# A change to a kernel

A Trainium2 kernel in raw Bass. Each change is traced through the code before it is run; then its result is given, and at the end why.

## The kernel

This version passes the check below. Parts that the changes do not touch are left out, as marked.

~~~python
from contextlib import ExitStack
import concourse.bass as bass
from concourse import mybir
F32 = mybir.dt.float32
F32R = mybir.dt.float32r
U32 = mybir.dt.uint32
I32 = mybir.dt.int32
ALU = mybir.AluOpType
ACT = mybir.ActivationFunctionType
AX = mybir.AxisListType
P = 128
EPS = 1e-5
def build(nc, x, ctx_t, w_attn, wr, br, w1, b1_t, w2, b2, out):
    B, S, D = x.shape
    H, DH = 8, D // 8
    E, HID = w1.shape[0], w1.shape[2]
    TT = S // P
    NT = B * TT
    HC = HID // P
    PAIRS = H // 2
    UNITS = TT * TT
    HQ = H * P
# ... lines 23 to 33 stand in the diff
        def ps(name, shape, dt=F32):
            return stack.enter_context(nc.psum_tensor(name, shape, dt))
        def sem(name):
            return stack.enter_context(nc.semaphore(name))
        ident = sb("ident", [P, P])
        neg_ident = sb("neg_ident", [P, P], F32R)
        iota8_u = sb("iota8_u", [P, E], U32)
        neg_half = sb("neg_half", [P, NT])
        minus_one = sb("minus_one", [P, NT])
# ... lines 43 to 53 left out
        x_all = sb("x_all", [P, NT, D])
        ctxT = sb("ctxT", [P, B, S])
        ln1_stats = sb("ln1_stats", [P, NT, 6])
        ln1_mv = sb("ln1_mv", [P, NT, 2])
        ln1_var = sb("ln1_var", [P, NT])
        ln1_rstd = sb("ln1_rstd", [P, NT])
        ln1_neg = sb("ln1_neg", [P, NT])
        ln1_off = sb("ln1_off", [P, NT])
        xn = sb("xn", [P, 3, TT, D])
        xnT = sb("xnT", [P, S])
        q_parts = sb("q_parts", [P, 2, S], F32R)
        k_parts = sb("k_parts", [P, 2, S], F32R)
        k_stack = sb("k_stack", [P, 2, PAIRS, S], F32R)
        q_stack = sb("q_stack", [P, 2, PAIRS, 2, S], F32R)
        v_pad = sb("v_pad", [P, 4, TT, H, 32])
        q_scratch = nc.dram_tensor("q_scratch", (2, P, 2, S), F32, kind="Internal").ap()
        k_scratch = nc.dram_tensor("k_scratch", (2, 2, P, 2, S), F32, kind="Internal").ap()
        shift_m = sb("shift_m", [P, 2, P], F32R)
        e_sb = sb("e_sb", [P, UNITS, HQ])
        half_sum = sb("half_sum", [P, HQ // 2])
        quarter_sum = sb("quarter_sum", [P, HQ // 4])
# ... lines 75 to 81 stand in the diff
        ln2_mv = sb("ln2_mv", [P, TT, 2])
        ln2_var = sb("ln2_var", [P, TT])
        ln2_rstd = sb("ln2_rstd", [P, TT])
        ln2_neg = sb("ln2_neg", [P, TT])
        ln2_off = sb("ln2_off", [P, TT])
        x1n = sb("x1n", [P, TT, D])
        x1T_hi = sb("x1T_hi", [P, 2, S], F32R)
        x1T_lo = sb("x1T_lo", [P, 2, S], F32R)
# ... lines 90 to 99 left out
        gatesT = sb("gatesT", [E, S])
        hT = sb("hT", [P, 2, HC, S])
# ... lines 102 to 104 left out
        h_ps = ps("h_ps", [P, HC * S])
        y_ps = ps("y_ps", [P, 2, BANK])
        misc_ps = ps("misc_ps", [P, BANK])
# ... lines 108 to 116 left out
        ln1_step, ln1_var_made, ln1_rstd_made, ln1_off_step, ln1_off_made, xn_made = (
            sem("ln1_step"), sem("ln1_var_made"), sem("ln1_rstd_made"), sem("ln1_off_step"), sem("ln1_off_made"),
            sem("xn_made"))
        xnT_done, xnT_taken = sem("xnT_done"), sem("xnT_taken")
        q_done, q_hi_made, q_lo_made = sem("q_done"), sem("q_hi_made"), sem("q_lo_made")
        k_done, k_hi_made, k_lo_made = sem("k_done"), sem("k_hi_made"), sem("k_lo_made")
        q_spilled, k_spilled, k_spilled2 = sem("q_spilled"), sem("k_spilled"), sem("k_spilled2")
        k_stack_in, q_stack_in = [sem("k_stack_in0"), sem("k_stack_in1")], [sem("q_stack_in0"), sem("q_stack_in1")]
        v_done, v_taken = sem("v_done"), sem("v_taken")
# ... lines 126 to 129 left out
        av_done, heads_taken, wo_done, x1_made = (
            sem("av_done"), sem("heads_taken"), sem("wo_done"), sem("x1_made"))
        ln2_step, ln2_var_made, ln2_neg_made, ln2_rstd_made, ln2_off_made, x1n_made = (
            sem("ln2_step"), sem("ln2_var_made"), sem("ln2_neg_made"), sem("ln2_rstd_made"), sem("ln2_off_made"),
            sem("x1n_made"))
        x1T_done, x1T_hi_made, x1T_lo_made = sem("x1T_done"), sem("x1T_hi_made"), sem("x1T_lo_made")
        logits_done, logits_made, router_step, gap_made, gap_exp_made, gates_made = (
            sem("logits_done"), sem("logits_made"), sem("router_step"), sem("gap_made"), sem("gap_exp_made"),
            sem("gates_made"))
        gatesT_done, gatesT_taken, b2_done, b2_added = (
            sem("gatesT_done"), sem("gatesT_taken"), sem("b2_done"), sem("b2_added"))
        h_done, relu_made, y_done, gated = sem("h_done"), sem("relu_made"), sem("y_done"), sem("gated")
        stored = [sem("stored0"), sem("stored1")]
        ROUTER_STEPS = 7
        def wait(eng, semaphore, n):
            if n > 0:
# ... lines 146 to 160 stand in the diff
            def spill_k(b):
                sp.wait_ge(k_hi_made, b + 1)
                sp.wait_ge(k_lo_made, b + 1)
                for part, spilled in enumerate((k_spilled, k_spilled2)):
                    src = k_parts[:, part, :].bitcast(F32).unsqueeze(1).to_broadcast([P, 2, S])
                    sp.dma_start(k_scratch[b % 2, part], src).then_inc(spilled, 16)
            def spill_q(b):
                sp.wait_ge(q_hi_made, b + 1)
                sp.wait_ge(q_lo_made, b + 1)
                sp.dma_start(q_scratch[b % 2], q_parts[:].bitcast(F32)).then_inc(q_spilled, 16)
            def load_k_stack(b):
                sp.wait_ge(k_spilled, 16 * (b + 1))
                sp.wait_ge(k_spilled2, 16 * (b + 1))
                wait(sp, scores_done, UNITS * (b - 1))
                for copy in range(2):
                    src = k_scratch[b % 2, copy].rearrange("(j r) c s -> (r c) j s", r=2 * DH)
                    sp.dma_start(k_stack[64 * copy:64 * copy + 64, b % 2, :, :].bitcast(F32),
                                 src).then_inc(k_stack_in[b % 2], 16)
            def load_q_stack(b):
                sp.wait_ge(q_spilled, 16 * (b + 1))
                wait(sp, scores_done, UNITS * (b - 1))
                if b < 2:
                    sp.wait_ge(q_zeroed[b], 1)
                src = q_scratch[b % 2].rearrange("(j o d) c s -> o (d c) j s", o=2, d=DH)
                for copy in range(2):
                    for odd in range(2):
                        row = 64 * copy + 32 * odd
                        sp.dma_start(q_stack[row:row + 32, b % 2, :, odd, :].bitcast(F32),
                                     src[odd]).then_inc(q_stack_in[b % 2], 16)
# ... lines 190 to 212 stand in the diff
            spill_k(0)
            spill_q(0)
            load_k_stack(0)
            load_q_stack(0)
            spill_k(1)
            spill_q(1)
# ... lines 219 to 282 stand in the diff
                                          w_qkvo[:, 2, :], start=True, stop=True)
                mm.then_inc(v_done, 1)
            def scores(b, u):
                n, kt, qt = UNITS * b + u, u // TT, u % TT
# ... lines 287 to 289 left out
                wait(pe, exp_made, n - 1)
                for j in range(PAIRS):
                    mm = nc.tensor.matmul(
                        score_ps[:, u % 2, 2 * j * P:(2 * j + 2) * P], k_stack[:, b % 2, j, kt * P:(kt + 1) * P],
                        q_stack[:, b % 2, j, :, qt * P:(qt + 1) * P], start=(j % 2 == 0), stop=True,
                        skip_group_check=True)
                mm.then_inc(scores_done, 1)
            def subtract_max(b, u):
                pe.wait_ge(max_made, UNITS * b + u + 1)
                m4 = shift_m[:, u % 2, :].unsqueeze(1).to_broadcast([P, BANK // P, P])
                for half in range(2):
                    mm = nc.tensor.matmul(score_ps[:, u % 2, half * BANK:(half + 1) * BANK], neg_ident[:], m4,
                                          start=False, stop=True, skip_group_check=True)
                mm.then_inc(shifted, 1)
            def attend_values(b):
                pe.wait_ge(attn_made, UNITS * (b + 1))
                pe.wait_ge(v_taken, min(b + 3, B))
                wait(pe, gatesT_taken, b)
                for odd in range(2):
                    for kt in range(TT):
# ... lines 310 to 316 stand in the diff
                pe.wait_ge(heads_taken, b + 1)
                for t in range(TT):
                    mm = nc.tensor.matmul(misc_ps[:, t * P:(t + 1) * P], headsT[:, t * P:(t + 1) * P],
                                          w_qkvo[:, 3, :], start=True, stop=True)
                mm.then_inc(wo_done, 1)
            def transpose_gates(b):
                pe.wait_ge(gates_made, b + 1)
                pe.wait_ge(v_taken, min(b + 4, B))
# ... lines 325 to 345 stand in the diff
                if roomy(j):
                    pe.wait_ge(exp_made, UNITS * B)
                    pe.wait_ge(relu_made, j - 1 if roomy(j - 1) else j)
                else:
                    wait(pe, relu_made, j)
                for c in range(HC):
                    for k, (w, xt) in enumerate(((w1_lo, x1T_hi), (w1_hi, x1T_lo), (w1_hi, x1T_hi))):
# ... lines 353 to 360 stand in the diff
                wait(pe, gated, j - 1)
                for t in range(TT):
                    for c in range(HC):
# ... lines 364 to 413 stand in the diff
                act.wait_ge(done, b + 1)
                nc.scalar.activation(dst, src, ACT.Copy).then_inc(made, 1)
            def normalise(dst, src, off, rstd, t):
                return nc.scalar.activation(dst, src, ACT.Identity, bias=off[:, t:t + 1], scale=rstd[:, t:t + 1])
            def make_xn(b):
                act.wait_ge(ln1_off_made, 1 if b == 2 else 2)
                wait(act, xnT_done, b - 2)
                for t in range(TT * b, TT * b + TT):
                    op = normalise(xn[:, b % 3, t - TT * b, :], x_all[:, t, :], ln1_off, ln1_rstd, t)
                op.then_inc(xn_made, 1)
            def make_x1n(b):
                act.wait_ge(ln2_off_made, b + 1)
                wait(act, x1T_done, b)
# ... lines 427 to 445 stand in the diff
                wait(act, av_done, b - 3)
                if b == 0:
                    act.wait_ge(v_zeroed, 1)
                dst = v_pad[:, b % 4].rearrange("p k (j o) (a d) -> p (k j) (o a) d", o=2, d=DH)[:, :, 0:4:3, :]
                take(dst, misc_ps[:, S:2 * S].rearrange("p (n o d) -> p n o d", o=2, d=DH), v_done, b, v_taken)
            def exponentiate(b, u):
                n = UNITS * b + u
                act.wait_ge(shifted, n + 1)
                wait(act, attn_made, n - 3)
                nc.scalar.activation(e_sb[:, u, :], score_ps[:, u % 2, :], ACT.Exp, scale=SCALE).then_inc(exp_made, 1)
            def invert_sum(b, u):
                n = UNITS * b + u
                act.wait_ge(sum_made, n + 1)
                nc.scalar.activation(log_sum[:, u, :], e_sum[:, u, :], ACT.Ln).then_inc(log_made, 1)
                act.wait_ge(log_made, n + 1)
                nc.scalar.activation(e_rcp[:, u, :], log_sum[:, u, :], ACT.Exp, scale=-1.0).then_inc(rcp_made, 1)
            def take_heads(b):
                wait(act, wo_done, b)
                take(headsT[:], misc_ps[:, 0:S], av_done, b, heads_taken)
            def take_gatesT(b):
                wait(act, b2_done, b)
                take(gatesT[:], misc_ps[0:E, 0:S], gatesT_done, b, gatesT_taken)
# ... lines 468 to 475 stand in the diff
                    op = nc.scalar.activation(hT[:, j % 2, c, :], hidden(j)[:, c * S:(c + 1) * S], ACT.Relu,
                                              bias=b1_sb[:, e * HC + c:e * HC + c + 1])
                op.then_inc(relu_made, 1)
            def split_w1(e):
# ... lines 480 to 521 stand in the diff
            act.dma_start(x_all[:, TT:2 * TT, :], x_rows[:, TT:2 * TT, :]).then_inc(x1_in, 16)
            act.dma_start(ctxT[:, 1, :], ctx_t[1]).then_inc(ctx_in[1], 16)
            act.dma_start(ctxT[:, 2, :], ctx_t[2]).then_inc(ctx_in[2], 16)
            act.dma_start(x_all[:, 2 * TT:NT, :], x_rows[:, 2 * TT:NT, :]).then_inc(x_in, 16)
            act.dma_start(wr_sb[:], wr).then_inc(small_in, 16)
# ... lines 527 to 544 stand in the diff
                for t in range(lo, hi):
                    op = nc.vector.bn_stats(ln1_stats[:, t, :], x_all[:, t, :])
                op.then_inc(ln1_step, 1)
                dve.wait_ge(ln1_step, 2 * at + 1)
                for t in range(lo, hi):
                    op = nc.vector.bn_aggr(ln1_mv[:, t, :], ln1_stats[:, t, :])
                op.then_inc(ln1_step, 1)
                dve.wait_ge(ln1_step, 2 * at + 2)
                nc.vector.tensor_scalar(ln1_var[:, lo:hi], ln1_mv[:, lo:hi, 1], EPS, None, ALU.add).then_inc(ln1_var_made, 1)
            def ln1_end(b, at):
                dve.wait_ge(ln1_rstd_made, at + 1)
                for t in range(TT * b, TT * b + TT):
                    op = nc.vector.tensor_scalar(xn[:, b % 3, t - TT * b, :], x_all[:, t, :], ln1_mv[:, t, 0:1], ln1_rstd[:, t:t + 1],
                                                 ALU.subtract, ALU.mult)
                op.then_inc(xn_made, 1)
# ... lines 560 to 565 stand in the diff
            def ln2(b):
                dve.wait_ge(x1_made, b + 1)
# ... lines 568 to 570 left out
                dve.wait_ge(ln2_step, 2 * b + 1)
                for t in range(TT):
# ... lines 573 to 579 stand in the diff
                dve.wait_ge(hi_made, b + 1)
                nc.vector.tensor_tensor(dst, misc_ps[:, half * S:(half + 1) * S], hi.bitcast(F32), ALU.subtract).then_inc(made, 1)
            def q_lo(b):
                low_part(q_parts[:, 1, :], 0, q_parts[:, 0, :], q_hi_made, b, q_lo_made)
            def k_lo(b):
                wait(dve, k_spilled2, 16 * b)
                low_part(k_parts[:, 1, :], 1, k_parts[:, 0, :], k_hi_made, b, k_lo_made)
            def x1T_low(b):
                wait(dve, h_done, E * (b - 1))
                low_part(x1T_lo[:, b % 2, :], 1, x1T_hi[:, b % 2, :], x1T_hi_made, b, x1T_lo_made)
            def head_max(b, u):
                dve.wait_ge(scores_done, UNITS * b + u + 1)
                nc.vector.tensor_reduce(shift_m[:, u % 2, :], score_ps[:, u % 2, :].rearrange("p (h q) -> p q h", h=H),
                                        AX.X, ALU.max).then_inc(max_made, 1)
            def normalize(b, u):
# ... lines 595 to 609 stand in the diff
                at = ROUTER_STEPS * b
                dve.wait_ge(logits_made, b + 1)
# ... lines 612 to 614 left out
                dve.wait_ge(router_step, at + 1)
# ... lines 616 to 619 left out
                dve.wait_ge(router_step, at + 2)
# ... lines 621 to 623 left out
            def make_gates(b):
                at = ROUTER_STEPS * b + 3
                dve.wait_ge(gap_exp_made, b + 1)
                nc.vector.tensor_scalar(gap_exp1[:], gap_exp[:], 1.0, None, ALU.add).then_inc(router_step, 1)
                dve.wait_ge(router_step, at + 1)
                nc.vector.reciprocal(gate_of[:, 0, :], gap_exp1[:]).then_inc(router_step, 1)
                dve.wait_ge(router_step, at + 2)
                nc.vector.tensor_tensor(gate_of[:, 1, :], gate_of[:, 0, :], gap_exp[:], ALU.mult).then_inc(router_step, 1)
                dve.wait_ge(router_step, at + 3)
                nc.vector.tensor_tensor(gated_onehot[:], onehot[:], gate_of[:].unsqueeze(3).to_broadcast([P, 2, TT, E]),
# ... lines 634 to 641 stand in the diff
                    dve.wait_ge(gates_made, b + 1)
                if e == B2_AFTER + 1:
                    dve.wait_ge(b2_added, b + 1)
                if e == E - 1:
                    wait(dve, stored[b % 2], 16 * (b // 2))
# ... lines 647 to 653 left out
            def add_b2(b):
                dve.wait_ge(b2_done, b + 1)
# ... lines 656 to 688 stand in the diff
            ln1_end(0, 0)
            k_lo(0)
            q_lo(0)
            dve.wait_ge(ident_made, 1)
            nc.vector.tensor_scalar(neg_ident[:], ident[:], -1.0, None, ALU.mult).then_inc(neg_ident_made, 1)
            dve.wait_ge(x1_in, 16)
            ln1(TT, 2 * TT, 1)
            ln1_end(1, 1)
            k_lo(1)
            nc.vector.memset(v_pad[:], 0.0).then_inc(v_zeroed, 1)
# ... lines 699 to 713 stand in the diff
                pool.wait_ge(ln1_var_made, at + 1)
                nc.gpsimd.tensor_tensor(ln1_rstd[:, lo:hi], ln1_var[:, lo:hi], neg_half[:, lo:hi],
                                        ALU.pow).then_inc(ln1_rstd_made, 1)
            def ln1_rest(lo, hi, at):
                ln1_rstd_of(lo, hi, at)
                nc.gpsimd.tensor_tensor(ln1_neg[:, lo:hi], ln1_mv[:, lo:hi, 0], minus_one[:, lo:hi],
                                        ALU.mult).then_inc(ln1_off_step, 1)
                pool.wait_ge(ln1_off_step, at - 1)
                pool.wait_ge(ln1_rstd_made, at + 1)
                nc.gpsimd.tensor_tensor(ln1_off[:, lo:hi], ln1_neg[:, lo:hi], ln1_rstd[:, lo:hi],
                                        ALU.mult).then_inc(ln1_off_made, 1)
            def head_sum(b, u):
                n = UNITS * b + u
# ... lines 727 to 735 left out
            def ln2_end(b):
                pool.wait_ge(ln2_var_made, b + 1)
                wait(pool, x1n_made, b)
# ... lines 739 to 741 left out
                nc.gpsimd.tensor_tensor(ln2_off[:], ln2_neg[:], ln2_rstd[:], ALU.mult).then_inc(ln2_off_made, 1)
            def split_w1(e):
# ... lines 744 to 757 stand in the diff
            pool.wait_ge(ident_zeroed, 1)
            nc.gpsimd.affine_select(out=ident[:], in_=ident[:], compare_op=ALU.not_equal, fill=1.0, base=0,
                                    pattern=[[-1, P]], channel_multiplier=1).then_inc(ident_made, 1)
            pool.wait_ge(neg_half_made, 2)
            ln1_rstd_of(0, TT, 0)
            ln1_rstd_of(TT, 2 * TT, 1)
# ... lines 764 to 772 stand in the diff
    import concourse.bacc as bacc
    from concourse.bass_utils import run_bass_kernel_spmd
    E, HID = L0_ffn_b1.shape
# ... lines 776 to 798 left out
~~~

## The check

Each version is built for the chip and then run in the instruction-level simulator with its race detector on. The run must end, and the outputs must be finite and agree with the reference within bounds. A version can fail by a data race, a semaphore race, a deadlock, NaN or inf, wrong values, a read of memory that it has not written, or a refusal by the build. The simulator fills memory that was never written with NaN and refuses most reads of bytes that still belong to an earlier tile. The race detector takes semaphore waits and drains, with what follows from them, as order. Queue order serves between TensorE's matmuls and transposes, except in the row-tile case below; on another engine it does not order a compute instruction's write after an earlier compute instruction's read, whatever the distance. It also counts as data races, when nothing orders them, two engines on one PSUM bank and 32-partition quadrant, reads included; two matmuls from different row tiles of one tiling mode into one bank and quadrant; and two Pool instructions in which different Q7 cores both read or both write the same 16 partitions, the cores being counted from each operand's start partition. A wait on an engine's compute instruction covers its earlier compute instructions. Most reads of SBUF or PSUM bytes last written under another tensor's name are refused, padding included.

## Change 1, to the kernel above

~~~diff
--- before.py
+++ after.py
@@ -23,11 +23,8 @@
     BANK = 512
     SCALE = float(DH) ** -0.5
     assert D == P and S == 256 and UNITS == 4 and HC == 2 and E == 8
-    SLOTS = 2 * UNITS
-    UP_AT, DOWN_AT, ACC_AT = SLOTS + 6, SLOTS + 7, SLOTS + 8
+    PERIODS = B + 5
     B2_AFTER = 2
-    TURNS = SLOTS * B + ACC_AT
-    SPLIT_AT = 2
     with ExitStack() as stack:
         def sb(name, shape, dt=F32):
             return stack.enter_context(nc.sbuf_tensor(name, shape, dt))
@@ -75,7 +72,7 @@
         e_sum = sb("e_sum", [P, UNITS, P])
         log_sum = sb("log_sum", [P, UNITS, P])
         e_rcp = sb("e_rcp", [P, UNITS, P])
-        attn = sb("attn", [P, TT, H, S])
+        attn = sb("attn", [P, 2, TT, H, S])
         headsT = sb("headsT", [P, S])
         x1 = sb("x1", [P, TT, D])
         ln2_stats = sb("ln2_stats", [P, TT, 6])
@@ -146,15 +143,10 @@
                 eng.wait_ge(semaphore, n)
         def there(b):
             return 0 <= b < B
-        def expert_at(m, at):
-            return m - at if 0 <= m - at < E * B else None
         def roomy(j):
-            return j + UP_AT >= SLOTS * B
+            return j >= E * (B - 1) - 2
         def hidden(j):
             return score_ps[:, 0, 0:HC * S] if roomy(j) and j % 2 else h_ps[:]
-        def roles(m):
-            i, s = divmod(m, SLOTS)
-            return i, s, i - 1, i - 2, i + 2
         block = stack.enter_context(nc.Block())
         @block.sync
         def _(sp):
@@ -190,23 +182,19 @@
             def store(b):
                 sp.wait_ge(gated, E * (b + 1))
                 sp.dma_start(out[b].rearrange("(t p) d -> p t d", p=P), y_out[:, b % 2]).then_inc(stored[b % 2], 16)
-            def turn(m):
-                i, s, f, g, coming = roles(m)
-                if m == 0:
+            def period(i):
+                if i == 2:
                     sp.dma_start(w1_sb[:], w1.rearrange("e d h -> d e h")).then_inc(w1_in, 16)
-                if m == 6:
+                if there(i - 5):
+                    store(i - 5)
+                if 2 <= i - 1 < B:
+                    spill_q(i - 1)
+                    load_q_stack(i - 1)
+                if i == 2:
                     sp.dma_start(w2_sb[:], w2.rearrange("e (c p) d -> p (e c) d", p=P)).then_inc(w2_in, 16)
-                if coming < B:
-                    if s == 3:
-                        spill_k(coming)
-                    elif s == 4:
-                        load_k_stack(coming)
-                    elif s == 6:
-                        spill_q(coming)
-                    elif s == 7:
-                        load_q_stack(coming)
-                if s == 7 and there(g):
-                    store(g)
+                if i < B:
+                    spill_k(i)
+                    load_k_stack(i)
             x_rows = x.rearrange("b (t p) d -> p (b t) d", p=P)
             sp.dma_start(x_all[:, 0:TT, :], x_rows[:, 0:TT, :]).then_inc(x0_in, 16)
             sp.dma_start(ctxT[:, 0, :], ctx_t[0]).then_inc(ctx_in[0], 16)
@@ -219,64 +207,56 @@
             load_k_stack(1)
             load_q_stack(1)
             sp.dma_start(ctxT[:, 3:B, :], ctx_t[3:B].rearrange("b d s -> d b s")).then_inc(ctx_rest_in, 16)
-            for m in range(TURNS):
-                turn(m)
+            for i in range(2, PERIODS):
+                period(i)
             for k in range(2):
                 sp.wait_ge(stored[k], 16 * len(range(k, B, 2)))
         @block.tensor
         def _(pe):
-            def project_k(b, f):
+            def project_k(b):
                 pe.wait_ge(ctx_in[b] if b < 3 else ctx_rest_in, 16)
                 if b == 1:
-                    pe.wait_ge(q_hi_made, 1)
                     pe.wait_ge(q_lo_made, 1)
-                if b > 1:
-                    pe.wait_ge(v_taken, b)
-                    wait(pe, heads_taken, f + 1)
+                elif b == 2:
+                    pe.wait_ge(v_taken, 2)
+                elif b > 2:
+                    pe.wait_ge(x1_made, b - 2)
                 nc.tensor.matmul(misc_ps[:, S:2 * S], w_qkvo[:, 1, :], ctxT[:, b, :], start=True, stop=True).then_inc(k_done, 1)
-            def transpose_tokens(b, f, g):
-                if there(b):
-                    pe.wait_ge(xn_made, b + 1)
-                    pe.wait_ge(k_hi_made, b + 1)
+            def transpose_xn(b):
+                pe.wait_ge(xn_made, b + 1)
+                if b >= 4:
+                    pe.wait_ge(b2_added, b - 3)
+                else:
                     pe.wait_ge(k_lo_made, b + 1)
-                if there(f):
-                    pe.wait_ge(x1_made, f + 1)
-                    pe.wait_ge(x1n_made, f + 1)
-                if there(g):
-                    pe.wait_ge(b2_added, g + 1)
-                if there(b):
-                    for t in range(TT):
-                        mm = nc.tensor.transpose(misc_ps[:, t * P:(t + 1) * P], xn[:, b % 3, t, :], ident[:])
-                    mm.then_inc(xnT_done, 1)
-                if there(f):
-                    for t in range(TT):
-                        mm = nc.tensor.transpose(misc_ps[:, S + t * P:S + (t + 1) * P], x1n[:, t, :], ident[:])
-                    mm.then_inc(x1T_done, 1)
+                for t in range(TT):
+                    mm = nc.tensor.transpose(misc_ps[:, t * P:(t + 1) * P], xn[:, b % 3, t, :], ident[:])
+                mm.then_inc(xnT_done, 1)
+            def transpose_x1n(b):
+                pe.wait_ge(x1n_made, b + 1)
+                if there(b + 3):
+                    pe.wait_ge(xnT_taken, b + 4)
+                else:
+                    pe.wait_ge(b2_added, b)
+                for t in range(TT):
+                    mm = nc.tensor.transpose(misc_ps[:, S + t * P:S + (t + 1) * P], x1n[:, t, :], ident[:])
+                mm.then_inc(x1T_done, 1)
             def project_q(b):
                 pe.wait_ge(xnT_taken, b + 1)
+                wait(pe, logits_made, b - 2)
                 nc.tensor.matmul(misc_ps[:, 0:S], w_qkvo[:, 0, :], xnT[:], start=True, stop=True).then_inc(q_done, 1)
             def route(b):
                 if b == 0:
                     pe.wait_ge(wr_hi_made, 1)
                     pe.wait_ge(wr_lo_made, 1)
+                pe.wait_ge(x1T_lo_made, b + 1)
                 for t in range(TT):
                     tok = slice(t * P, (t + 1) * P)
                     for k, (xt, w) in enumerate(((x1T_hi, wr_lo), (x1T_lo, wr_hi), (x1T_hi, wr_hi))):
                         mm = nc.tensor.matmul(misc_ps[:, S + t * E:S + (t + 1) * E], xt[:, b % 2, tok], w[:],
                                               start=(k == 0), stop=(k == 2), skip_group_check=True)
                 mm.then_inc(logits_done, 1)
-            def project_q_and_route(b, f):
-                if there(f):
-                    pe.wait_ge(x1T_hi_made, f + 1)
-                    pe.wait_ge(x1T_lo_made, f + 1)
-                if there(b):
-                    project_q(b)
-                if there(f):
-                    route(f)
-            def project_v(b, f):
-                pe.wait_ge(q_hi_made, max(b + 1, 2))
+            def project_v(b):
                 pe.wait_ge(q_lo_made, max(b + 1, 2))
-                wait(pe, logits_made, f + 1)
                 wait(pe, v_taken, b)
                 for t in range(TT):
                     mm = nc.tensor.matmul(misc_ps[:, S + t * P:S + (t + 1) * P], ctxT[:, b, t * P:(t + 1) * P],
@@ -310,7 +290,7 @@
                         for g in range(PAIRS):
                             h = 2 * g + odd
                             mm = nc.tensor.matmul(misc_ps[32 * g:32 * g + 32, 0:S], v_pad[:, b % 4, kt, h, :],
-                                                  attn[:, kt, h, :], start=(odd == 0 and kt == 0),
+                                                  attn[:, b % 2, kt, h, :], start=(odd == 0 and kt == 0),
                                                   stop=(odd == 1 and kt == TT - 1))
                 mm.then_inc(av_done, 1)
             def project_out(b):
@@ -325,21 +305,20 @@
                 for t in range(TT):
                     mm = nc.tensor.transpose(misc_ps[0:E, t * P:(t + 1) * P], gates[:, b % 2, t, :], ident[:])
                 mm.then_inc(gatesT_done, 1)
-            def gated_b2(b, f, coming):
+            def gated_b2(b):
                 pe.wait_ge(gatesT_taken, b + 1)
-                if there(f):
-                    pe.wait_ge(x1_made, f + 1)
-                if there(coming):
-                    pe.wait_ge(k_hi_made, coming + 1)
-                    pe.wait_ge(k_lo_made, coming + 1)
+                if there(b + 4):
+                    pe.wait_ge(k_lo_made, b + 5)
+                elif there(b + 1):
+                    pe.wait_ge(x1_made, b + 2)
                 for t in range(TT):
                     mm = nc.tensor.matmul(misc_ps[:, t * P:(t + 1) * P], gatesT[:, t * P:(t + 1) * P], b2_sb[:],
                                           start=True, stop=True)
                 mm.then_inc(b2_done, 1)
-            def expert_up(j):
-                b, e = divmod(j, E)
-                pe.wait_ge(x1T_hi_made, b + 1)
-                pe.wait_ge(x1T_lo_made, b + 1)
+            def expert_up(b, e):
+                j = E * b + e
+                if e == 0:
+                    pe.wait_ge(x1T_lo_made, b + 1)
                 if b == 0:
                     pe.wait_ge(w1_hi_made, e + 1)
                     pe.wait_ge(w1_lo_made, e + 1)
@@ -353,8 +332,8 @@
                         mm = nc.tensor.matmul(hidden(j)[:, c * S:(c + 1) * S], w[:, e, c * P:(c + 1) * P], xt[:, b % 2, :],
                                               start=(k == 0), stop=(k == 2))
                 mm.then_inc(h_done, 1)
-            def expert_down(j):
-                e = j % E
+            def expert_down(b, e):
+                j = E * b + e
                 if j == 0:
                     pe.wait_ge(w2_in, 16)
                 pe.wait_ge(relu_made, j + 1)
@@ -364,50 +343,82 @@
                         mm = nc.tensor.matmul(y_ps[:, j % 2, t * D:(t + 1) * D], hT[:, j % 2, c, t * P:(t + 1) * P],
                                               w2_sb[:, e * HC + c, :], start=(c == 0), stop=(c == HC - 1))
                 mm.then_inc(y_done, 1)
-            def turn(m):
-                i, s, f, g, coming = roles(m)
-                if s == 1 and there(f):
+            def period(i):
+                kv, coming, now, f, g, old = i, i - 1, i - 2, i - 3, i - 4, i - 5
+                if 2 <= coming < B:
+                    transpose_xn(coming)
+                if there(old):
+                    expert_up(old, 6)
+                if there(f):
+                    subtract_max(f, 3)
+                if there(g):
+                    transpose_x1n(g)
+                if there(old):
+                    expert_down(old, 5)
+                if there(now):
+                    scores(now, 0)
+                if there(old):
+                    expert_up(old, 7)
+                    expert_down(old, 6)
+                if there(g):
+                    route(g)
+                    expert_up(g, 0)
+                if there(old):
+                    expert_down(old, 7)
+                if there(now):
+                    scores(now, 1)
+                if 2 <= coming < B:
+                    project_q(coming)
+                if there(g):
+                    expert_up(g, 1)
+                if there(now):
+                    subtract_max(now, 0)
+                if there(g):
+                    expert_down(g, 0)
+                if 2 <= coming < B:
+                    project_v(coming)
+                if there(g):
+                    expert_up(g, 2)
+                    expert_down(g, 1)
+                    transpose_gates(g)
+                if there(now):
+                    scores(now, 2)
+                    subtract_max(now, 1)
+                if there(g):
+                    expert_up(g, 3)
+                if there(f):
                     attend_values(f)
-                if s % 2 == 0:
-                    n = m // 2
-                    if n < UNITS * B:
-                        subtract_max(n // UNITS, n % UNITS)
-                    if n + 1 < UNITS * B:
-                        scores((n + 1) // UNITS, (n + 1) % UNITS)
-                if s == 0 and there(g):
-                    transpose_gates(g)
-                if s == 2:
-                    if there(coming):
-                        project_k(coming, f)
-                    if there(f):
-                        project_out(f)
-                if (j := expert_at(m, UP_AT)) is not None:
-                    expert_up(j)
-                if s == 3 and there(g):
-                    gated_b2(g, f, coming)
-                elif s == 4:
-                    transpose_tokens(coming, f, g)
-                elif s == 5:
-                    project_q_and_route(coming, f)
-                elif s == 6 and there(coming):
-                    project_v(coming, f)
-                if (j := expert_at(m, DOWN_AT)) is not None:
-                    expert_down(j)
+                if there(now):
+                    subtract_max(now, 2)
+                if there(g):
+                    expert_down(g, 2)
+                if there(f):
+                    project_out(f)
+                if there(g):
+                    expert_up(g, 4)
+                if there(now):
+                    scores(now, 3)
+                if kv < B:
+                    project_k(kv)
+                if there(g):
+                    expert_down(g, 3)
+                    expert_up(g, 5)
+                    gated_b2(g)
+                    expert_down(g, 4)
             pe.wait_ge(ident_made, 1)
             pe.wait_ge(wq_in, 16)
-            project_k(0, -1)
-            transpose_tokens(0, -1, -1)
+            project_k(0)
+            transpose_xn(0)
             project_q(0)
-            project_k(1, -1)
-            transpose_tokens(1, -1, -1)
+            project_k(1)
+            transpose_xn(1)
             project_q(1)
-            scores(0, 0)
-            project_v(0, -1)
-            project_v(1, -1)
+            project_v(0)
+            project_v(1)
             pe.wait_ge(neg_ident_made, 1)
             pe.wait_ge(small_in, 64)
-            for m in range(TURNS):
-                turn(m)
+            for i in range(2, PERIODS):
+                period(i)
         @block.scalar
         def _(act):
             def take(dst, src, done, b, made):
@@ -427,19 +438,16 @@
                 for t in range(TT):
                     op = normalise(x1n[:, t, :], x1[:, t, :], ln2_off, ln2_rstd, t)
                 op.then_inc(x1n_made, 1)
-            def take_k_hi(b, f):
-                wait(act, x1_made, f + 1)
+            def take_k_hi(b):
                 wait(act, k_spilled, 16 * b)
                 take(k_parts[:, 0, :], misc_ps[:, S:2 * S], k_done, b, k_hi_made)
-            def take_xnT(b, f):
-                wait(act, x1T_done, f + 1)
+            def take_xnT(b):
                 wait(act, q_done, b)
                 take(xnT[:], misc_ps[:, 0:S], xnT_done, b, xnT_taken)
             def take_x1T_hi(b):
                 wait(act, h_done, E * (b - 1))
                 take(x1T_hi[:, b % 2, :], misc_ps[:, S:2 * S], x1T_done, b, x1T_hi_made)
-            def take_q_hi(b, f):
-                wait(act, logits_done, f + 1)
+            def take_q_hi(b):
                 wait(act, q_spilled, 16 * b)
                 take(q_parts[:, 0, :], misc_ps[:, 0:S], q_done, b, q_hi_made)
             def take_v(b):
@@ -468,8 +476,8 @@
             def gap_power(b):
                 act.wait_ge(gap_made, b + 1)
                 nc.scalar.activation(gap_exp[:], gap[:], ACT.Exp).then_inc(gap_exp_made, 1)
-            def relu(j):
-                e = j % E
+            def relu(b, e):
+                j = E * b + e
                 act.wait_ge(h_done, j + 1)
                 wait(act, y_done, j - 1)
                 for c in range(HC):
@@ -480,42 +488,63 @@
                 if e == 0:
                     act.wait_ge(w1_in, 16)
                 nc.scalar.activation(w1_hi[:, e, :], w1_sb[:, e, :], ACT.Copy).then_inc(w1_hi_made, 1)
-            def turn(m):
-                i, s, f, g, coming = roles(m)
-                if s % 2 == 0:
-                    n = m // 2
-                    if n < UNITS * B:
-                        exponentiate(n // UNITS, n % UNITS)
-                if s == 0 and there(g):
+            def period(i):
+                kv, coming, now, f, g, old = i, i - 1, i - 2, i - 3, i - 4, i - 5
+                if there(g):
+                    make_x1n(g)
+                if 2 <= coming < B:
+                    take_xnT(coming)
+                if there(old):
+                    relu(old, 6)
+                if there(g):
+                    take_x1T_hi(g)
+                if there(f):
+                    exponentiate(f, 3)
+                if there(old):
+                    relu(old, 7)
+                if there(f):
+                    invert_sum(f, 2)
+                if there(g):
+                    relu(g, 0)
+                if kv < B:
+                    make_xn(kv)
+                if 2 <= coming < B:
+                    take_q_hi(coming)
+                if there(g):
+                    gap_power(g)
+                    relu(g, 1)
+                if there(now):
+                    exponentiate(now, 0)
+                if there(f):
+                    invert_sum(f, 3)
+                if 2 <= coming < B:
+                    take_v(coming)
+                if there(g):
+                    relu(g, 2)
                     take_gatesT(g)
-                if s == 1 and there(f):
+                if there(now):
+                    exponentiate(now, 1)
+                    invert_sum(now, 0)
+                if 0 <= now < 2:
+                    split_w1(4 * now)
+                    split_w1(4 * now + 1)
+                if there(g):
+                    relu(g, 3)
+                if there(f):
                     take_heads(f)
-                if s == 5:
-                    if there(coming):
-                        take_xnT(coming, f)
-                    if there(f):
-                        take_x1T_hi(f)
-                if s % 2 == 0:
-                    n = m // 2 - 1
-                    if 0 <= n < UNITS * B:
-                        invert_sum(n // UNITS, n % UNITS)
-                if s == 3 and there(coming):
-                    take_k_hi(coming, f)
-                if s == 6 and there(coming):
-                    take_q_hi(coming, f)
-                if s == 7 and there(f):
-                    gap_power(f)
-                if (j := expert_at(m, UP_AT)) is not None:
-                    relu(j)
-                if s == 3 and there(f):
-                    make_x1n(f)
-                if s == 7:
-                    if there(coming):
-                        take_v(coming)
-                    if there(i + 3):
-                        make_xn(i + 3)
-                if 0 <= m - SPLIT_AT < E:
-                    split_w1(m - SPLIT_AT)
+                if there(now):
+                    exponentiate(now, 2)
+                if there(g):
+                    relu(g, 4)
+                if kv < B:
+                    take_k_hi(kv)
+                if there(now):
+                    invert_sum(now, 1)
+                if there(g):
+                    relu(g, 5)
+                if 0 <= now < 2:
+                    split_w1(4 * now + 2)
+                    split_w1(4 * now + 3)
             act.dma_start(w_qkvo[:], w_attn).then_inc(wq_in, 16)
             nc.scalar.preload_act_table_set("natural_log_exp_and_others")
             x_rows = x.rearrange("b (t p) d -> p (b t) d", p=P)
@@ -527,18 +556,17 @@
             act.dma_start(br_sb[:], br.unsqueeze(0).to_broadcast([P, E])).then_inc(small_in, 16)
             act.dma_start(b1_sb[:], b1_t).then_inc(small_in, 16)
             act.dma_start(b2_sb[:], b2).then_inc(small_in, 16)
-            take_k_hi(0, -1)
-            take_xnT(0, -1)
-            take_q_hi(0, -1)
-            take_k_hi(1, -1)
-            take_xnT(1, -1)
-            take_q_hi(1, -1)
-            make_xn(2)
+            take_k_hi(0)
+            take_xnT(0)
+            take_q_hi(0)
+            take_k_hi(1)
+            take_xnT(1)
+            take_q_hi(1)
             take_v(0)
             take_v(1)
             act.wait_ge(small_in, 64)
-            for m in range(TURNS):
-                turn(m)
+            for i in range(2, PERIODS):
+                period(i)
         @block.vector
         def _(dve):
             def ln1(lo, hi, at):
@@ -560,6 +588,7 @@
             def add_residual(b):
                 dve.wait_ge(wo_done, b + 1)
                 wait(dve, gated, E * b - E + 1)
+                wait(dve, x1n_made, b)
                 nc.vector.tensor_tensor(x1[:].rearrange("p t d -> p (t d)"), misc_ps[:, 0:S],
                                         x_all[:, TT * b:TT * b + TT, :].rearrange("p t d -> p (t d)"),
                                         ALU.add).then_inc(x1_made, 1)
@@ -573,7 +602,6 @@
                     op = nc.vector.bn_aggr(ln2_mv[:, t, :], ln2_stats[:, t, :])
                 op.then_inc(ln2_step, 1)
                 dve.wait_ge(ln2_step, 2 * b + 2)
-                wait(dve, x1n_made, b)
                 nc.vector.tensor_scalar(ln2_var[:], ln2_mv[:, :, 1], EPS, None, ALU.add).then_inc(ln2_var_made, 1)
                 nc.vector.tensor_scalar(ln2_neg[:], ln2_mv[:, :, 0], -1.0, None, ALU.mult).then_inc(ln2_neg_made, 1)
             def low_part(dst, half, hi, hi_made, b, made):
@@ -595,15 +623,13 @@
                 kt, qt = u // TT, u % TT
                 dve.wait_ge(rcp_made, UNITS * b + u + 1)
                 if u == 0:
-                    wait(dve, av_done, b)
-                nc.vector.tensor_tensor(attn[:, kt, :, qt * P:(qt + 1) * P],
+                    wait(dve, av_done, b - 1)
+                nc.vector.tensor_tensor(attn[:, b % 2, kt, :, qt * P:(qt + 1) * P],
                                         e_sb[:, u, :].rearrange("p (h q) -> p h q", h=H),
                                         e_rcp[:, u, :].unsqueeze(1).to_broadcast([P, H, P]),
                                         ALU.mult).then_inc(attn_made, 1)
-            def take_logits(b, coming):
+            def take_logits(b):
                 dve.wait_ge(logits_done, b + 1)
-                if there(coming):
-                    dve.wait_ge(q_hi_made, coming + 1)
                 nc.vector.tensor_tensor(logits[:], misc_ps[:, S:S + TT * E].rearrange("p (t e) -> p t e", e=E),
                                         br_sb[:].unsqueeze(1).to_broadcast([P, TT, E]), ALU.add).then_inc(logits_made, 1)
             def choose_experts(b):
@@ -634,8 +660,8 @@
                                         ALU.mult).then_inc(router_step, 1)
                 dve.wait_ge(router_step, at + 4)
                 nc.vector.tensor_tensor(gates[:, b % 2], gated_onehot[:, 0], gated_onehot[:, 1], ALU.add).then_inc(gates_made, 1)
-            def add_expert(j):
-                b, e = divmod(j, E)
+            def add_expert(b, e):
+                j = E * b + e
                 dve.wait_ge(y_done, j + 1)
                 wait(dve, gated, j)
                 if e == 0:
@@ -656,33 +682,58 @@
                 dve.wait_ge(gated, E * b + B2_AFTER + 1)
                 nc.vector.tensor_tensor(acc[:].rearrange("p t d -> p (t d)"), misc_ps[:, 0:S],
                                         acc[:].rearrange("p t d -> p (t d)"), ALU.add).then_inc(b2_added, 1)
-            def turn(m):
-                i, s, f, g, coming = roles(m)
-                n = m // 2
-                if s % 2 == 1 and n + 1 < UNITS * B:
-                    head_max((n + 1) // UNITS, (n + 1) % UNITS)
-                if s == 2 and there(f):
+            def period(i):
+                kv, coming, now, f, g, old = i, i - 1, i - 2, i - 3, i - 4, i - 5
+                if there(old):
+                    add_expert(old, 5)
+                if there(now):
+                    head_max(now, 0)
+                if there(old):
+                    add_expert(old, 6)
+                if there(g):
+                    take_logits(g)
+                    choose_experts(g)
+                if there(f):
+                    normalize(f, 2)
+                if 2 <= coming < B:
+                    q_lo(coming)
+                if there(old):
+                    add_expert(old, 7)
+                if there(g):
+                    make_gates(g)
+                if there(now):
+                    head_max(now, 1)
+                if there(f):
+                    normalize(f, 3)
+                if there(now):
+                    head_max(now, 2)
+                if there(g):
+                    add_expert(g, 0)
+                if there(now):
+                    normalize(now, 0)
+                if there(g):
+                    add_expert(g, 1)
+                if there(f):
                     add_residual(f)
+                if there(g):
+                    add_expert(g, 2)
+                if there(f):
                     ln2(f)
-                if s == 3 and there(coming):
-                    k_lo(coming)
-                if s == 3 and there(g):
+                if kv < B:
+                    k_lo(kv)
+                if there(now):
+                    head_max(now, 3)
+                if there(g):
                     add_b2(g)
-                if s == 5 and there(f):
+                    add_expert(g, 3)
+                if there(now):
+                    normalize(now, 1)
+                if i == 2:
+                    ln1(3 * TT, NT, 3)
+                if there(g):
+                    add_expert(g, 4)
+                if there(f):
                     x1T_low(f)
-                if (j := expert_at(m, ACC_AT)) is not None:
-                    add_expert(j)
-                if s == 6:
-                    if there(f):
-                        take_logits(f, coming)
-                    if there(coming):
-                        q_lo(coming)
-                    if there(f):
-                        choose_experts(f)
-                if s == 7 and there(f):
-                    make_gates(f)
-                if s % 2 == 0 and 0 <= n - 1 < UNITS * B:
-                    normalize((n - 1) // UNITS, (n - 1) % UNITS)
             nc.vector.memset(q_stack[:, 0].bitcast(F32), 0.0).then_inc(q_zeroed[0], 1)
             dve.wait_ge(x0_in, 16)
             ln1(0, TT, 0)
@@ -699,15 +750,13 @@
             q_lo(1)
             dve.wait_ge(x_in, 16)
             ln1(2 * TT, 3 * TT, 2)
-            head_max(0, 0)
-            ln1(3 * TT, NT, 3)
             dve.wait_ge(small_in, 64)
             nc.vector.tensor_copy(wr_hi[:], wr_sb[:]).then_inc(wr_hi_made, 1)
             dve.wait_ge(wr_hi_made, 1)
             nc.vector.tensor_tensor(wr_lo[:], wr_sb[:], wr_hi[:].bitcast(F32), ALU.subtract).then_inc(wr_lo_made, 1)
             dve.wait_ge(pool_made, 1)
-            for m in range(TURNS):
-                turn(m)
+            for i in range(2, PERIODS):
+                period(i)
         @block.gpsimd
         def _(pool):
             def ln1_rstd_of(lo, hi, at):
@@ -744,14 +793,24 @@
                 pool.wait_ge(w1_hi_made, e + 1)
                 nc.gpsimd.tensor_tensor(w1_lo[:, e, :], w1_sb[:, e, :], w1_hi[:, e, :].bitcast(F32),
                                         ALU.subtract).then_inc(w1_lo_made, 1)
-            def turn(m):
-                i, s, f, g, coming = roles(m)
-                if s == 2 and there(f):
+            def period(i):
+                now, f = i - 2, i - 3
+                if there(now):
+                    head_sum(now, 0)
+                    head_sum(now, 1)
+                if there(f):
                     ln2_end(f)
-                if s % 2 == 0 and m // 2 < UNITS * B:
-                    head_sum(m // 2 // UNITS, m // 2 % UNITS)
-                if 0 <= m - SPLIT_AT < E:
-                    split_w1(m - SPLIT_AT)
+                if there(now):
+                    head_sum(now, 2)
+                    if 0 <= now < 2:
+                        split_w1(4 * now)
+                        split_w1(4 * now + 1)
+                    head_sum(now, 3)
+                if i == 2:
+                    ln1_rest(3 * TT, NT, 3)
+                if 0 <= now < 2:
+                    split_w1(4 * now + 2)
+                    split_w1(4 * now + 3)
             nc.gpsimd.memset(neg_half[:], -0.5).then_inc(neg_half_made, 1)
             nc.gpsimd.memset(minus_one[:], -1.0).then_inc(neg_half_made, 1)
             nc.gpsimd.memset(ident[:], 0.0).then_inc(ident_zeroed, 1)
@@ -764,9 +823,8 @@
             nc.gpsimd.memset(q_stack[:, 1].bitcast(F32), 0.0).then_inc(q_zeroed[1], 1)
             nc.gpsimd.iota(iota8_u[:].bitcast(I32), pattern=[[1, E]], base=0, channel_multiplier=0).then_inc(pool_made, 1)
             ln1_rest(2 * TT, 3 * TT, 2)
-            ln1_rest(3 * TT, NT, 3)
-            for m in range(TURNS):
-                turn(m)
+            for i in range(2, PERIODS):
+                period(i)
 def kernel(x, ctx_1024, L0_xattn_W_Q, L0_xattn_W_K, L0_xattn_W_V, L0_xattn_W_O, L0_ffn_Wr, L0_ffn_br,
            L0_ffn_W1, L0_ffn_b1, L0_ffn_W2, L0_ffn_b2):
     import numpy as np
~~~

### Trace

1. The hunks, in order.
 - Constants: SLOTS, the *_AT values, TURNS and SPLIT_AT go; PERIODS = B+5 comes.
 - `attn` gains a leading dim of 2: TT*H*S*4 = 16 KiB more per partition.
 - `roomy(j)` becomes `j >= E*(B-1)-2`; `expert_at` and `roles` go.
 - SP: `turn` becomes `period(i)`, i from 2 to B+4, with new spill and load order.
 - PE: changed waits in project_k, transpose_xn, transpose_x1n, project_q, route, project_v, gated_b2 and expert_up; `attn[:, b % 2]`; new schedule and prologue.
 - ACT: fewer waits in the take_* functions; new schedule; prologue `make_xn(2)` goes.
 - DVE: add_residual gains a wait on x1n_made and ln2 loses it; normalize waits av_done b-1; take_logits loses q_hi_made; new schedule; `ln1(3*TT, NT, 3)` moves into period 2.
 - Pool: new schedule; `ln1_rest(3*TT,NT,3)` moves into period 2.

2. Space. SBUF grows by 16 KiB per partition. Large known tensors with S=256, D=128, P=128: q_stack 2*4*2*256*4 = 16 KiB, k_stack 8 KiB, v_pad 4*2*8*32*4 = 8 KiB, e_sb 4*1024*4 = 16 KiB, attn 32 KiB, hT 4 KiB, w1 tensors 8 KiB each for three, w2 8 KiB. x_all is NT*512 bytes and ctxT B*1 KiB, and B is not printed. Some sizes are in omitted lines, so no total can be formed; the listed ones plus 2 KiB per batch leave room for a moderate B.

3. PSUM. score_ps is indexed `[:, u % 2, ...]` with HQ = 1024 columns, so two slots of two banks. h_ps is one bank, y_ps two, misc_ps one: 8 banks. misc_ps is one bank shared by PE, ACT and DVE, so every misc access must be ordered against every other engine's accesses to the same 32-partition quadrant, halves included. Its full chain must be followed.

4. Prologue of PE on misc: project_k(0); transpose_xn(0) waits k_lo_made 1, which follows k_hi; project_q(0) waits xnT_taken 1; project_k(1) waits q_lo_made 1; transpose_xn(1) waits k_lo_made 2; project_q(1); project_v(0) waits q_lo_made max(1,2)=2; project_v(1) waits v_taken 1. DVE order is k_lo(0), q_lo(0), k_lo(1), q_lo(1), which agrees. ACT take_v(0) needs v_zeroed, set before q_lo(1). These chains close. SP spills k and q 0 and 1 on the hi/lo counts.

5. Period 2 (kv=2, coming=1, now=0). PE: scores(0,0), scores(0,1), subtract_max(0,0), scores(0,2), subtract_max(0,1), subtract_max(0,2), scores(0,3), project_k(2) waiting v_taken 2. scores(n) waits exp_made n-1: scores(2) needs exp 1, which ACT gives after shifted 1. subtract_max(2) needs max_made 3 after scores 3, and DVE has head_max 0,1,2. scores(3) needs exp_made 2, and ACT issues exp(0,1) earlier. No cycle there. Does omitting `subtract_max(now,3)` lose it? It is `subtract_max(f,3)` at the next period.

6. ACT in period 2: make_xn(2) first, since only kv is in range. It waits ln1_off_made 1 and xnT_done b-2 = 0 for b=2. ln1_off_made comes from the Pool prologue's ln1_rest(2*TT,3*TT,2). Then exp(0,0), exp(0,1), invert_sum(0,0), split_w1 0,1, exp(0,2), take_k_hi(2), invert_sum(0,1), split_w1 2,3. invert_sum(0,0) needs Pool head_sum(0,0), which needs exp 1 by its use. split_w1(0) waits w1_in, which SP period(2) starts first.
 Pool: head_sum 0, 1, 2, split 0, 1, head_sum(0,3), ln1_rest(3), split 2, 3. head_sum(0,3) waits exp_made 4, and exp(0,3) is issued in ACT's period 3 as `exponentiate(f,3)`. Pool's ln1_rest(3) and split 2,3 then wait until period 3. Who needs these early? make_xn(3) in period 3 waits ln1_off_made 2.

7. ACT in period 3 (kv=3, coming=2, now=1, f=0): take_xnT(2), exponentiate(0,3), invert_sum(0,2), make_xn(3), take_q_hi(2), and so on. exponentiate(0,3) waits shifted 4 from PE subtract_max(0,3), after transpose_xn(2), in period 3. That needs max_made 4 from head_max(0,3), DVE period 2, after k_lo(2). k_lo(2) needs k_hi_made 3 from ACT period 2, and `wait(dve, k_spilled2, 32)` from prologue spills. Then DVE: normalize(0,1) waits rcp_made 2, from ACT invert_sum(0,1) after take_k_hi(2). Then `ln1(3*TT, NT, 3)`. Pool's ln1_rest(3) waits ln1_var_made 4. All are forward, so no cycle.
 Inside ln1_rest, `pool.wait_ge(ln1_off_step, at - 1)` gives 2 for at=3, with two increments. Closed. Rows 3*TT to NT are loaded by x_in, waited in the prologue.

8. SP in period 2: w1 load; `2 <= i-1` fails for i=2; w2 load; spill_k(2) and load_k_stack(2), the latter waiting scores_done UNITS*1 = 4, satisfied by scores(0,3). spill_k(2) writes k_scratch[0]; the earlier reader is load_k_stack(0). Is that read ordered? spill_k waits only k_hi_made and k_lo_made 3. project_k(2) precedes k_hi(2) and follows scores(0,3) on PE; scores has waits in left-out lines 287-289, evidently for k_stack_in and q_stack_in. Scores of batch 0 need k_stack_in[0] to hold correct data, and PE order puts project_k(2) after them. The chain closes on that wait, whose text is unseen. spill_q(2) follows q_hi(2), after project_q(2), after scores(1,0) in period 3, likewise later than load_q_stack(0).
 load_q_stack(2) in period 3 waits scores_done 4. It precedes spill_k(3), which waits k_hi_made 4; load_k_stack(3) waits scores_done 8. No cycle.

9. misc_ps ring in a steady period. Take f=b, g=b-1, now=b+1, coming=b+2, kv=b+3.
 PE order: transpose_xn(coming), transpose_x1n(g), route(g), project_q(coming), project_v(coming), transpose_gates(g), attend_values(f), project_out(f), project_k(kv), gated_b2(g).
 - transpose_xn(c), c>=4, waits b2_added c-3. gated_b2 ran in the previous period with g' = c-4; b2_added c-3 covers index c-4. For c<4 it waits k_lo_made c+1; project_k(c) was the last misc user. For c=4, period 5: previous period 4 had g=0 and gated_b2(0). For c=3, period 4: previous period 3 had g=-1. Closed.
 - transpose_x1n(g) waits xnT_taken g+4: coming = g+3. Closed. x1n_made g+1 is also required.
 - route(g) waits x1T_lo_made g+1. The DVE low part of g must be issued. DVE's list has `x1T_low(f)` at the end of its period, f = i-3, while PE transposes x1n(g) in the next period, so x1T_low of that index sits one DVE period earlier and blocks there until PE gets to it. This needs tracing in step 10.
 - project_q(c) waits logits_made c-2 = g+2?

10. project_q(c) takes `wait(pe, logits_made, b - 2)`: c = g+3, so c-2 = g+1, which covers logits index g. Closed; the guess in step 9 was one high.
 x1T_low(f) at DVE period i waits x1T_hi_made f+1. ACT does take_x1T_hi(g) at period i+1, after make_x1n(g), take_xnT(coming), relu(old,6). PE does transpose_xn, expert_up(old,6), subtract_max(f,3), transpose_x1n(g) before it. Do these need DVE work after x1T_low? transpose_xn needs b2_added from add_b2(g), before x1T_low. expert_up(old,6) waits relu_made; relu(old,6) waits y_done of expert 4, done in period i. subtract_max(f,3) needs head_max(now,3), earlier. No cycle. take_xnT waits q_done only.

11. DVE next: add_expert(old,5) needs expert_down(old,5); PE places that after transpose_x1n, and it waits gated j-1, covering expert 3. head_max(now,0) follows scores(now,0). add_expert(old,6) before take_logits(g); PE issues expert_down(old,6), then route(g). expert_up(g,0), expert_down(old,7) waits gated through 5. Then normalize(f,2) needs rcp from invert_sum(f,2); ACT reaches it after relu(old,7), needing y_done through 5. q_lo(coming) needs q_hi, on ACT after invert_sum(f,2), relu(g,0), make_xn(kv). make_gates(g) needs gap_power(g), next on ACT. Closed.

12. Remaining misc links. project_v waits q_lo_made; transpose_gates waits v_taken min(b+4,B) = coming+1; attend_values waits gatesT_taken b = g+1; project_out waits heads_taken; project_k(kv) waits x1_made kv-2 = f+1; gated_b2(g) waits k_lo_made g+5 = kv+1. At the tail, kv>=B: gated_b2 waits x1_made g+2 = f+1; with no coming, transpose_x1n waits b2_added g. The period kv=B has coming=B-1, there(g+3) true. At kv=B+1, g=B-3, g+3=B, so b2_added B-3 covers index B-4, the previous one. route after that, then transpose_gates: v_taken B only; is logits reading ordered? gates_made follows logits. Closed. At i=3, project_k(3) waits x1_made 1. Closed.

13. DVE `add_residual(f)` sits after add_expert(g,1); it waits wo_done f+1 and gated E*f-E+1 = E*g+1. PE order: expert_down(g,1), transpose_gates, expert_up(g,3), attend_values(f), subtract_max(now,2), expert_down(g,2), project_out(f). attend_values waits attn_made 4(f+1), from normalize(f,3), earlier. normalize(now,0) needs invert_sum(now,0), on ACT after gatesT. expert_down(g,2) waits gated through 0. Closed. x1n_made f = g+1 was issued at the period's start.
 x_all slice x1: the x1 reuse by make_x1n is covered by the moved wait. Pool's ln2_end waits x1n_made b.

14. hidden(j) on score_ps slot 0 for odd roomy j, j >= E*(B-1)-2: expert index 6 and 7 of batch B-2, then batch B-1. Odd first: (B-2,7), issued at old=B-2, period B+3, where now = B+1 is absent and f = B. Scores' last subtract_max(B-1,3) came at f=B-1, period B+2. At j roomy, PE waits exp_made UNITS*B; exp(B-1,3) is at period B+2. At period B+3 it is satisfied. For (B-2,6), even, h_ps: waits relu_made j-1 if roomy(j-1) else j, giving j. For (B-2,7): relu_made j-1, so relu of 5 done. Score_ps reader head_max earlier, implied via max_made. Closed. Even j reuse of h_ps: (B-1,0) waits relu j-1, covering j-2.

15. attn double buffer: normalize(now,0) for b writes attn[b%2] waiting av_done b-1, so batch b-2 consumed. attend_values(f) reads f%2, different from now%2. e_sb: exponentiate waits attn_made n-3, that is slot u of the previous batch. exp(now,0) needs attn_made for (f,0), normalised last period. exp(now,2) needs (f,2): normalize(f,2), before. exp(f,3) needs normalize(f-1,3), previous period. Closed. e_sum and log_sum slots by u: head_sum(n+4) needs rcp readers; its waits are in omitted lines, while exp n+4 follows attn_made n+1, which covers normalize, e_rcp and log.
 shift_m[u%2]: head_max(now,2) rewrites slot 0 after scores(now,2), which is after subtract_max(now,0) on PE. head_max(now,0) rewrites after scores(now,0), past subtract_max(f,2). head_max(now,1) is after scores(now,1), past subtract_max(f,3). Closed.

16. Moved buffers. xn[b%3]: make_xn(kv) waits xnT_done kv-2, meaning index kv-3. Closed. xnT: take waits q_done b. k_parts[0]: take_k_hi waits k_spilled 16b; the other reader k_lo(b-1) is covered through PE. q_parts[1]: q_lo(b) has no q_spilled wait, but q_hi_made follows ACT's `q_spilled, 16*b`. headsT and gatesT reuse wait wo_done b and b2_done b. v_pad[b%4]: take_v(coming) waits av_done b-3, batch b-4 read. gates b%2 and gap single: gap_power(g) follows gap_made. make_gates(g) reads gap_exp before the next gap_power, whose gap_made is later DVE work; DVE's make_gates increments imply it done. x1T_hi[b%2] waits h_done E*(b-1), covering b-2. logits is DVE-only, its queue waits by router_step.

17. w1 split: DVE-independent; splits 4..7 in period 3; expert_up(0,e) in period 4. Pool's last split(7) follows head_sum(1,3), which needs exp(1,3) at ACT period 4, after make_x1n(0) and take_x1T_hi(0). expert_up(0,6) is in period 5, expert_up(0,5) needs w1_lo 6 = splits 4,5, issued before head_sum(1,3). make_x1n(0) needs ln2_end(0), Pool period 3, ahead of head_sum(1,2). Closed.

18. Forecast: no cycle or unordered pair is found on the printed lines. The riskiest access is misc_ps under the new ring, above all transpose_xn after gated_b2, closed by `pe.wait_ge(b2_added, b - 3)`. Residual doubt lies in left-out lines and B.

Verdict before the run: it passes the check (chance of passing: 75 in 100).

### Result

The version passed the check.

## Why change 1 passed

A near version deadlocked:

~~~text
DeadlockException: Deadlock detected!
simulate(): machine quiescent with 51 timeline(s) still parked — deadlock:
  core 0 I-101: parked on SemWait { wait: SyncWait { sync_type: semaphore, id: 132, ant_name: Some("q_hi_made"), wait_mode: sem_ge_imm, wait_value: Some(3), wait_reg: None }, receive_overhead_ns: 0 }
  core 0 I-1842: parked on SemWait { wait: SyncWait { sync_type: semaphore, id: 151, ant_name: Some("sum_made"), wait_mode: sem_ge_imm, wait_value: Some(2), wait_reg: None }, receive_overhead_ns: 8 }
[cut]
~~~

From that version to this one:

~~~diff
--- before.py
+++ after.py
@@ -526,4 +526,7 @@
                     exponentiate(now, 1)
                     invert_sum(now, 0)
+                if 0 <= now < 2:
+                    split_w1(4 * now)
+                    split_w1(4 * now + 1)
                 if there(g):
                     relu(g, 3)
@@ -540,7 +543,7 @@
                 if there(g):
                     relu(g, 5)
-                if now < 2:
-                    for e in range(4 * now, 4 * now + 4):
-                        split_w1(e)
+                if 0 <= now < 2:
+                    split_w1(4 * now + 2)
+                    split_w1(4 * now + 3)
             act.dma_start(w_qkvo[:], w_attn).then_inc(wq_in, 16)
             nc.scalar.preload_act_table_set("natural_log_exp_and_others")
@@ -795,17 +798,16 @@
                 if there(now):
                     head_sum(now, 0)
-                    if now < 2:
+                    head_sum(now, 1)
+                if there(f):
+                    ln2_end(f)
+                if there(now):
+                    head_sum(now, 2)
+                    if 0 <= now < 2:
                         split_w1(4 * now)
-                    head_sum(now, 1)
-                    if now < 2:
                         split_w1(4 * now + 1)
-                if there(f):
-                    ln2_end(f)
-                if there(now):
-                    head_sum(now, 2)
                     head_sum(now, 3)
                 if i == 2:
                     ln1_rest(3 * TT, NT, 3)
-                if now < 2:
+                if 0 <= now < 2:
                     split_w1(4 * now + 2)
                     split_w1(4 * now + 3)
~~~

The easiest place to break is the w1 split, which ties the ACT and Pool queues both ways. On Pool, `split_w1` waits `w1_hi_made, e + 1`; on ACT, `invert_sum` waits `sum_made, n + 1`, which appears to come from Pool's `head_sum`, whose body is left out.

In the near version Pool ran `head_sum(now, 0)`, then `split_w1(4 * now)`, then `head_sum(now, 1)`. ACT issued all four splits at the period's end, after `invert_sum(now, 1)`. At i = 2 Pool waits for `w1_hi_made` 1, ACT waits for `sum_made` 2, and each increment stands behind the other wait. I-1842, on `sum_made` 2, fits `invert_sum(0, 1)`. I-101, on `q_hi_made` 3, is likely `spill_q(2)`, downstream: `take_q_hi(2)` comes in ACT's next period.

Here Pool's `head_sum(now, 1)` comes before any split, and ACT issues splits 0 and 1 right after `invert_sum(now, 0)`. By the printed order either move alone would open this cycle (not run). Adding `0 <=` is inert, since i starts at 2.

The rule comes from the code: a wait at a queue's head holds all that follows it. The trace's misc_ps ring closes too, for example by `pe.wait_ge(b2_added, b - 3)`.

On a chip. No chip run of this version is shown, and a pass in the simulator leaves that open.

The trace in hindsight. The forecast was right. Step 6 decided it: it lists ACT's splits 0 and 1 before `invert_sum(0,1)` and Pool's `head_sum` 0, 1, 2 before any split. The trace never puts the cycle of `sum_made` 2 against `w1_hi_made` 1 as a question, and step 18 ranked misc_ps first.

False words: step 6, "since only kv is in range": at i = 2 `now` is 0, also in range. Step 9, "c-2 = g+2", is put right in step 10 as g+1. Step 17, "expert_up(0,e) in period 4": experts 6 and 7 come in period 5, as it then says of 6. Step 10, "take_xnT waits q_done only": through `take` it also waits `xnT_done`, `b + 1`. Step 17, "DVE-independent": Pool's splits 2 and 3 stand behind `head_sum(0, 3)`, which step 6 has wait on `exp(0, 3)` and so on DVE's `head_max(0, 3)`, and behind `ln1_rest`, which waits `ln1_var_made` 4 from DVE.

Steps 6, 8 and 15 rest on left-out waits of `head_sum` and `scores`. The pass settles the doubts on space and on B for the simulator.

To carry over. When work on two in-order queues is rescheduled and each queue waits on the other, write both queues' orders side by side and check that no increment stands behind a wait that needs it, here `split_w1` against `head_sum` and `invert_sum`.
